# A change to a kernel

A Trainium2 kernel in raw Bass. Each change is traced through the code before it is run; then its result is given, and at the end why.

## The inputs

The reference program's inputs, by name, type and shape:

~~~text
x: float32 [32, 128, 512]
ctx_2048: float32 [32, 128, 512]
L0_attn_Wq: float32 [512, 512]
L0_attn_Wk: float32 [512, 512]
L0_attn_Wv: float32 [512, 512]
L0_attn_Wo: float32 [512, 512]
L0_xattn_gamma: float32 []
L0_ffn_w1: float32 [2048, 512]
L0_ffn_b1: float32 [2048]
L0_ffn_ln_g: float32 [2048]
L0_ffn_ln_b: float32 [2048]
L0_ffn_w2: float32 [512, 2048]
L0_ffn_b2: float32 [512]
~~~

## The kernel

This version passes the check below. Parts that the changes do not touch are left out, as marked.

~~~python
from contextlib import ExitStack
import concourse.bass as bass
import numpy as np
from concourse import mybir
F32 = mybir.dt.float32
F32R = mybir.dt.float32r
BF16 = mybir.dt.bfloat16
ALU = mybir.AluOpType
ACT = mybir.ActivationFunctionType
AX = mybir.AxisListType
P = 128
S = 128
D = 512
KC = D // P
NH = 16
DH = D // NH
HPC = P // DH
XH = 8
XD = S // XH
F = 2048
FC = F // P
EPS = 1e-5
MASKED = -1e30
PARTS = 3
X_PARTS = ((0, 3), (48, 2), (80, 1))
C_PARTS = (0, 0, 0, 1, 1, 2)
STACK = XD * len(C_PARTS)
ROWS = STACK + PARTS
# ... lines 29 to 41 stand in the diff
        wo_lo = sb("wo_lo", [P, KC, D], F32R)
        ident = sb("ident", [P, P])
        ident_b = sb("ident_b", [P, P], BF16)
        mask4 = sb("mask4", [P, HPC, P], BF16)
        cos = sb("cos", [P, DH])
        sin = sb("sin", [P, DH])
        xT = sb("xT", [P, D])
        xT_hi = sb("xT_hi", [P, KC, P], F32R)
        xT_lo = sb("xT_lo", [P, KC, P], F32R)
# ... lines 51 to 53 left out
        q_rot = sb("q_rot", [P, D])
        k_sin = sb("k_sin", [P, D])
        k_cos = sb("k_cos", [P, D])
        k_rot = sb("k_rot", [P, D])
        v1 = sb("v1", [P, NH, DH + 1])
        qT = sb("qT", [P, KC, P])
        kT = sb("kT", [P, KC, HPC, P])
        smax = sb("smax", [P, NH])
        prob = sb("prob", [P, NH, P])
        probT = sb("probT", [P, NH, P])
        rden = sb("rden", [P, NH])
# ... lines 65 to 67 left out
        x1_sum = sb("x1_sum", [P, D])
        bn = sb("bn", [P, 6])
        mv = sb("mv", [P, 2])
        vare = sb("vare", [P, 1])
        neg_half = sb("neg_half", [P, 1])
        rstd = sb("rstd", [P, 1])
        x1 = sb("x1", [P, D])
        x1_part = sb("x1_part", [P, PARTS, D], BF16)
        x1_rest = sb("x1_rest", [P, D])
        c_in = sb("c_in", [P, D])
        c_part = sb("c_part", [P, PARTS, D], BF16)
# ... lines 79 to 85 stand in the diff
        pool_const = sem("pool_const")
        xT_ld = sem("xT_ld")
        x_ld = sem("x_ld")
        c_ld = sem("c_ld")
# ... lines 90 to 95 stand in the diff
        v_done = sem("v_done")
        q_rope = sem("q_rope")
        k_rope = sem("k_rope")
        tr_done = sem("tr_done")
        trT_done = sem("trT_done")
        score_done = sem("score_done")
        smax_done = sem("smax_done")
        sub_done = sem("sub_done")
        exp_done = sem("exp_done")
        pT_done = sem("pT_done")
        pT_act = sem("pT_act")
        pT_dve = sem("pT_dve")
        av_done = sem("av_done")
        rden_done = sem("rden_done")
        o_done = sem("o_done")
        oT_done = sem("oT_done")
        oT_hi_done = sem("oT_hi_done")
# ... lines 113 to 174 stand in the diff
        @block.gpsimd
        def _(pool):
            pool.memset(neg_half[:, :], -0.5).then_inc(pool_const, 1)
            def copy(out, in_):
                pool.sem_inc(pool_passed, 1)
# ... lines 180 to 186 stand in the diff
                pool.tensor_tensor(xT_lo[:, :, :], xT[:, :].rearrange("p (c n) -> p c n", c=KC),
# ... lines 188 to 195 stand in the diff
                for e in range(2):
                    pool.tensor_tensor(s3[:, :, e:DH:2], q3[:, :, 1 - e:DH:2],
                                       sin[:, e:DH:2].unsqueeze(1).broadcast_to([P, NH, DH // 2]),
                                       ALU.mult).then_inc(q_rope, 1)
                pool.tensor_tensor(r3, q3, cos[:, :].unsqueeze(1).broadcast_to([P, NH, DH]),
                                   ALU.mult).then_inc(q_rope, 1)
                pool.wait_ge(q_rope, 4 * b + 3)
                pool.tensor_tensor(q_rot[:, :], q_rot[:, :], q_sin[:, :], ALU.add).then_inc(q_rope, 1)
            def split3(src, part, rest, s, b):
                copy(part[:, 0, :], src).then_inc(s, 1)
                pool.wait_ge(s, 4 * b + 1)
                pool.tensor_tensor(rest, src, part[:, 0, :], ALU.subtract).then_inc(s, 1)
                pool.wait_ge(s, 4 * b + 2)
                copy(part[:, 1, :], rest).then_inc(s, 1)
# ... lines 210 to 219 stand in the diff
                pool.tensor_scalar(x1[:, :], x1_sum[:, :], mv[:, 0:1], rstd[:, 0:1], ALU.subtract,
                                   ALU.mult).then_inc(x1_done, 1)
                pool.wait_ge(x1_done, b + 1)
# ... lines 223 to 315 stand in the diff
            dve.memset(v1[:, :, :].rearrange("p h d -> p (h d)"), 1.0).then_inc(rden_done, 1)
            for n in range(4):
# ... lines 318 to 328 stand in the diff
                for e in range(2):
                    dve.tensor_tensor(s3[:, :, e:DH:2], k3[:, :, 1 - e:DH:2],
                                      sin[:, e:DH:2].unsqueeze(1).broadcast_to([P, NH, DH // 2]),
                                      ALU.mult).then_inc(k_rope, 1)
                dve.tensor_tensor(c3, k3, cos[:, :].unsqueeze(1).broadcast_to([P, NH, DH]),
                                  ALU.mult).then_inc(k_rope, 1)
                dve.wait_ge(k_rope, 4 * b + 4)
                dve.tensor_tensor(k_rot[:, :], k_cos[:, :], k_sin[:, :], ALU.add).then_inc(k_rope, 1)
            def out_low(b):
# ... lines 338 to 399 stand in the diff
                n = 0
                for a, b in ((a_hi, b_hi), (a_hi, b_lo), (a_lo, b_hi)):
                    for c in range(KC):
# ... lines 403 to 483 stand in the diff
    with ExitStack() as ctx:
        def sb(name, shape, dt=F32):
            return ctx.enter_context(nc.sbuf_tensor("b_" + name, shape, dt))
        def sem(name):
            return ctx.enter_context(nc.semaphore("b_" + name))
        xs = [[sb(f"xs{p}{g}", [ROWS, XG, D], BF16) for g in range(2)] for p in range(2)]
        cs = [[sb(f"cs{p}{g}", [ROWS, XG, D], BF16) for g in range(2)] for p in range(2)]
        ident = sb("ident", [P, P])
        cT_in = sb("cT_in", [P, KC, S])
        vT = [sb(f"vT{p}", [P, KC, XH, 2 * XD]) for p in range(2)]
        prob = [sb(f"prob{i}", [P, D]) for i in range(8)]
        smax = [sb(f"smax{g}", [P, XG * KC]) for g in range(2)]
# ... lines 496 to 501 left out
        rden = sb("rden", [P, XH * D // P])
# ... lines 503 to 506 left out
        const_ld = sem("const_ld")
# ... lines 508 to 511 left out
        score_done = sem("score_done")
        exp_done = sem("exp_done")
# ... lines 514 to 518 left out
        av_done = sem("av_done")
# ... lines 520 to 522 left out
        rden_done = sem("rden_done")
# ... lines 524 to 609 left out
            def values(s, p, first=False):
                b = 2 * s + p
                pool.wait_ge(cT_ld, 16 * b + 16)
                if not first:
                    pool.wait_ge(av_done, XH * (b - 1))
                pool.sem_inc(pool_passed, 1)
                pool.tensor_scalar(vT[p][:, :, :, 0:XD], cT_in[:, :, :].rearrange("p c (h d) -> p c h d", h=XH),
                                   1.0, 0.0, ALU.mult, ALU.add).then_inc(vT_done, 1)
# ... lines 618 to 625 left out
            def step(s, p, first, last):
                store_max(s, p, 1)
                if not last:
                    values(*after(s, p), first=first)
                    store_max(*after(s, p), 0)
# ... lines 631 to 641 left out
            def step(t, first, second=False):
                for n in range(XH):
                    for j in range(XG):
                        u = XG * n + j
                        act.wait_ge(score_done, UNITS * t + u + 1)
                        if j == 0 and not (first and n < 2):
                            act.wait_ge(av_done, XH * t + n - 1)
                        act.activation(prob[u % 8][:, :], e_ps[u % 2][:, :], ACT.Exp, scale=0.25).then_inc(
                            exp_done, 1)
                    if n == 1 and not first:
                        copy_heads(t - 1, 1, first=second)
                    if n == 5:
                        copy_heads(t, 0, first=first)
# ... lines 655 to 696 left out
            def step(s, p, first, second, last):
                t = 2 * s + p
                for n in range(XH):
                    if not last:
                        for j in range(XG):
                            unit_max(t + 1, XG * n + j)
                    if n == 0:
                        split_max(s, p, 1, first=first)
                    if n == 4 and not last:
                        split_max(*after(s, p), 0)
                    if n == 5 and not first:
                        reciprocals(t - 1, first=second)
# ... lines 709 to 777 left out
def feed_forward(nc, NB, t_in, scratch, stage, w_ld, out):
    N1 = F // D
    with ExitStack() as ctx:
        def sb(name, shape, dt=F32):
            return ctx.enter_context(nc.sbuf_tensor("c_" + name, shape, dt))
        def sem(name):
            return ctx.enter_context(nc.semaphore("c_" + name))
# ... lines 785 to 791 left out
        ident_b = sb("ident_b", [P, P], BF16)
# ... lines 793 to 799 left out
        rden = sb("rden", [P, D])
        x1 = sb("x1", [P, D])
# ... lines 802 to 852 left out
        const_ld = sem("const_ld")
# ... lines 854 to 901 left out
        out_st = sem("out_st")
        pool_passed = sem("pool_passed")
# ... lines 904 to 920 stand in the diff
                         (b1[:, :], t_in["b1"].partition_broadcast(P)),
                         (ln_g[:, :], t_in["ln_g"].partition_broadcast(P)),
                         (ln_b[:, :], t_in["ln_b"].partition_broadcast(P)),
                         (b2[:, :], t_in["b2"].partition_broadcast(P))):
                sp.dma_start(c, d).then_inc(const_ld, 16)
            def step(t, on):
                if on(0):
                    if later(t):
                        sp.wait_ge(x2_sum_done, t)
                    src = scratch["heads"][bass.ds(t * (2 * P), 2 * P), :].rearrange(
                        "(h r) q -> h r q", r=2 * XD)[:, 0:XD, :]
                    sp.dma_start(head[:, :], src).then_inc(up_ld, 16)
                    src = scratch["rden"][bass.ds(t * XH, XH), :].unsqueeze(1).broadcast_to([XH, XD, D])
                    sp.dma_start(rden[:, :], src).then_inc(up_ld, 16)
                    sp.dma_start(x1[:, :], rows(scratch["x1"], t)).then_inc(up_ld, 16)
                if on(1):
                    sp.wait_ge(x2_done, t)
                    sp.dma_start(rows(scratch["x2"], t - 1), x2[:, :]).then_inc(x2_st, 16)
                if on(5):
                    b = t - 5
                    sp.wait_ge(x2_st, 16 * b + 16)
                    if later(b):
                        sp.wait_ge(y_sum_done, b)
                    sp.dma_start(x2_again[:, :], rows(scratch["x2"], b)).then_inc(x2_again_ld, 16)
# ... lines 945 to 951 stand in the diff
        def _(pool):
            pool.memset(neg_half[:, :], -0.5).then_inc(pool_const, 1)
            pool.memset(magic[:, :], ROUND).then_inc(pool_const, 1)
            def clip(m):
                for c in range(KC):
                    part = stage[m][:, c * F:(c + 1) * F]
                    pool.wait_ge(w_scaled, KC * m + c + 1)
                    pool.tensor_scalar(part, part, ROUND - 1.0, ROUND + 1.0, ALU.max, ALU.min).then_inc(w_clipped, 1)
            def x2_norm(b):
# ... lines 961 to 970 left out
                pool.tensor_scalar(x2[:, :], x2_sum[:, :], up_mv[:, 0:1], up_rstd[:, 0:1], ALU.subtract,
                                   ALU.mult).then_inc(x2_done, 1)
# ... lines 973 to 1005 left out
            def gain(b):
                pool.wait_ge(norm_done, b + 1)
                pool.tensor_tensor(h_norm[:, :], h_norm[:, :], ln_g[:, :], ALU.mult).then_inc(gain_done, 1)
# ... lines 1009 to 1021 left out
                if on(2):
                    gain(t - 2)
            pool.wait_ge(pool_const, 2)
# ... lines 1025 to 1031 stand in the diff
            act.wait_ge(w_ld, 32)
            for c in range(KC):
                if c:
                    act.wait_ge(w_abs_done, c)
                act.activation(h_square[:, :], stage[1][:, c * F:(c + 1) * F], ACT.Abs,
                               accum_out=w_abs[:, 1, c:c + 1]).then_inc(w_abs_done, 1)
            def scale(m):
                act.wait_ge(w_red, 3 * m + 7)
                for c in range(KC):
                    part = stage[m][:, c * F:(c + 1) * F]
                    act.activation(part, part, ACT.Identity, bias=magic[:, 0:1],
                                   scale=w_scale[:, m:m + 1]).then_inc(w_scaled, 1)
# ... lines 1044 to 1056 left out
            def normalise(b):
                act.wait_ge(mid_bias_done, b + 1)
                if later(b):
                    act.wait_ge(h_ln_done, b)
                act.activation(h_norm[:, :], h_act[:, :], ACT.Identity, bias=mid_bias[:, 0:1],
                               scale=mid_rstd[:, 0:1]).then_inc(norm_done, 1)
# ... lines 1063 to 1082 left out
            def hq_transposed(b):
                for g in range(2):
# ... lines 1085 to 1087 left out
                    act.activation(hqT[:, 8 * g:8 * g + 8, :], hqT_ps[g][:, :].rearrange("p (c n) -> p c n", c=8),
                                   ACT.Copy).then_inc(hqT_done, 1)
            def step(t, on):
# ... lines 1091 to 1094 left out
                if on(2):
                    normalise(t - 2)
# ... lines 1097 to 1102 left out
                if on(0):
                    xq_transposed(t)
                if on(3):
# ... lines 1106 to 1112 stand in the diff
            for c in range(KC):
                dve.tensor_reduce(w_abs[:, 0, c:c + 1], stage[0][:, c * F:(c + 1) * F], AX.X, ALU.add,
                                  apply_absolute_value=True).then_inc(w_red, 1)
            def mean(m):
# ... lines 1117 to 1119 left out
                dve.tensor_reduce(w_sum[:, m:m + 1], w_abs[:, m, :], AX.X, ALU.add).then_inc(w_red, 1)
                dve.wait_ge(w_tot, m + 1)
                dve.tensor_scalar(w_mean[:, m:m + 1], y_ps[:, m:m + 1], 1.0 / (D * F), EPS, ALU.mult,
                                  ALU.max).then_inc(w_red, 1)
                dve.wait_ge(w_red, 3 * m + 6)
                dve.reciprocal(w_scale[:, m:m + 1], w_mean[:, m:m + 1]).then_inc(w_red, 1)
            def unshift(m):
                dst = (w1 if m == 0 else w2)[:, :, :].rearrange("p a b -> p (a b)")
                for c in range(KC):
                    dve.wait_ge(w_clipped, KC * m + c + 1)
                    dve.tensor_scalar(dst[:, c * F:(c + 1) * F], stage[m][:, c * F:(c + 1) * F], -ROUND, None,
                                      ALU.add).then_inc(w_done, 1)
# ... lines 1132 to 1202 left out
            def residual(b):
                dve.wait_ge(y_done, b + 1)
                dve.wait_ge(x2_again_ld, 16 * b + 16)
                if later(b):
                    dve.wait_ge(result_done, b)
                dve.tensor_tensor(y_sum[:, :], y[:, :], x2_again[:, :], ALU.add).then_inc(y_sum_done, 1)
# ... lines 1209 to 1233 left out
            def step(t, on):
# ... lines 1235 to 1267 left out
                if on(5):
                    residual(t - 5)
# ... lines 1270 to 1276 left out
                    quantise_h(t - 4)
            mean(0)
# ... lines 1279 to 1285 stand in the diff
            for m in range(2):
                pe.wait_ge(w_red, 3 * m + 5)
                pe.matmul(y_ps[:, m:m + 1], ones[:, :], w_sum[:, m:m + 1], start=True, stop=True).then_inc(w_tot, 1)
            def transpose_h(b, g):
                pe.wait_ge(hq_done, b + 1)
                if later(b):
                    pe.wait_ge(hqT_done, 2 * b - 1 + g)
                for c in range(8):
                    at = (8 * g + c) * P
                    last = pe.transpose(hqT_ps[g][:, c * P:(c + 1) * P], hq[:, at:at + P], ident_b[:, :])
# ... lines 1296 to 1323 left out
            def step(t, on):
                if on(3):
                    transpose_h(t - 3, 0)
                if on(0):
                    transpose_x2(t)
                if on(3):
                    transpose_h(t - 3, 1)
                if on(0):
# ... lines 1332 to 1338 stand in the diff
    x1 = dram("scratch_x1", [NB * P, D])
    x2 = dram("scratch_x2", [NB * P, D])
    x_part = dram("scratch_x_part", [NB * PARTS * P, D], BF16)
    c_part = dram("scratch_c_part", [NB * PARTS * P, D], BF16)
    heads = dram("scratch_heads", [NB * 2 * P, D])
    rden = dram("scratch_rden", [NB * XH, D])
    per_part = rden.rearrange("r (c q) -> (r c) q", q=XH * D // P)
    self_attention(nc, NB, t_in, {"x1": x1, "x_part": x_part, "c_part": c_part})
    with ExitStack() as ctx:
        stage = [ctx.enter_context(nc.sbuf_tensor(f"stage{m}", [P, KC * F], F32)) for m in range(2)]
        w_ld = ctx.enter_context(nc.semaphore("w_ld"))
# ... lines 1350 to 1366 left out
def kernel(**inputs):
# ... lines 1368 to 1370 left out
    x, ctx = a["x"], a["ctx_2048"]
    NB = x.shape[0]
# ... lines 1373 to 1387 left out
    t_in = {k[3:]: nc.dram_tensor(k, v.shape, mybir.dt.from_np(v.dtype), kind="ExternalInput").ap()
            for k, v in arrays.items()}
    for k in ("ident_b", "mask"):
        t_in[k] = t_in[k].bitcast(BF16)
# ... lines 1392 to 1395 left out
~~~

## The check

Each version is built for the chip and then run in the instruction-level simulator with its race detector on. The run must end, and the outputs must be finite and agree with the reference within bounds. A version can fail by a data race, a semaphore race, a deadlock, NaN or inf, wrong values, a read of memory that it has not written, or a refusal by the build. The simulator fills memory that was never written with NaN and refuses most reads of bytes that still belong to an earlier tile.

## Change 1, to the kernel above

~~~diff
--- before.py
+++ after.py
@@ -29,13 +29,24 @@
 ROUND = 12582912.0
 def rows(ap, b, n=P):
     return ap[bass.ds(b * n, n), :]
+def later(b):
+    return not (isinstance(b, int) and b == 0)
+def pipeline(eng, NB, depth, step, weights=None):
+    for t in range(depth + 1):
+        step(t, lambda k: k <= t)
+        if weights and t == 1:
+            weights()
+    with eng.Fori(depth + 1, NB) as t:
+        step(t, lambda k: True)
+    for t in range(NB, NB + depth):
+        step(t, lambda k: t - k < NB)
 def self_attention(nc, NB, t_in, scratch):
     with ExitStack() as ctx:
         def sb(name, shape, dt=F32):
             return ctx.enter_context(nc.sbuf_tensor("a_" + name, shape, dt))
         def sem(name):
             return ctx.enter_context(nc.semaphore("a_" + name))
-        stage = sb("stage", [P, KC, D])
+        stage = [sb(f"stage{n}", [P, KC, D]) for n in range(4)]
         w_hi = sb("w_hi", [P, KC, 3 * D], F32R)
         w_lo = sb("w_lo", [P, KC, 3 * D], F32R)
         wo_hi = sb("wo_hi", [P, KC, D], F32R)
@@ -79,7 +90,7 @@
         c_rest = sb("c_rest", [P, D])
         bank = [ctx.enter_context(nc.psum_tensor(f"a_bank{i}", [P, D], F32)) for i in range(8)]
         v_ps, q_ps, k_ps, o_ps = bank[4], bank[5], bank[6], bank[7]
-        w_ld = sem("w_ld")
+        w_ld = [sem(f"w_ld{n}") for n in range(4)]
         const_ld = sem("const_ld")
         w_hi_done = sem("w_hi_done")
         w_lo_done = sem("w_lo_done")
@@ -90,6 +101,7 @@
         x1_st = sem("x1_st")
         part_st = sem("part_st")
         cpart_st = sem("cpart_st")
+        xT_hi_done = sem("xT_hi_done")
         xT_split = sem("xT_split")
         proj_done = sem("proj_done")
         q_raw_done = sem("q_raw_done")
@@ -113,62 +125,66 @@
         oT_lo_done = sem("oT_lo_done")
         out_done = sem("out_done")
         sum_done = sem("sum_done")
-        bn_done = sem("bn_done")
-        mv_done = sem("mv_done")
-        vare_done = sem("vare_done")
+        stat_done = sem("stat_done")
         rstd_done = sem("rstd_done")
         x1_done = sem("x1_done")
         x1_split = sem("x1_split")
         c_split = sem("c_split")
-        xT_hi_done = sem("xT_hi_done")
         pool_passed = sem("pool_passed")
         dve_passed = sem("dve_passed")
+        CONSTS = 4 + HPC
         block = ctx.enter_context(nc.Block())
         @block.sync
         def _(sp):
+            def load_weight(n, w):
+                sp.dma_start(stage[n][:, :, :], t_in[w]).then_inc(w_ld[n], 16)
+            def step(t, on):
+                if on(0):
+                    if later(t):
+                        sp.wait_ge(xT_split, t)
+                    sp.dma_start(xT[:, :], rows(t_in["xT"], t)).then_inc(xT_ld, 16)
+                if on(1):
+                    b = t - 1
+                    if later(b):
+                        sp.wait_ge(sum_done, b)
+                    sp.dma_start(x[:, :], rows(t_in["x"], b)).then_inc(x_ld, 16)
+                if on(3):
+                    b = t - 3
+                    sp.wait_ge(x1_done, b + 1)
+                    sp.dma_start(rows(scratch["x1"], b), x1[:, :]).then_inc(x1_st, 16)
+                    sp.wait_ge(x1_split, 4 * b + 4)
+                    for j in range(PARTS):
+                        dst = scratch["x_part"][bass.ds(b * PARTS * P + j * P, P), :]
+                        sp.dma_start(dst.rearrange("(d h) q -> h d q", h=XH), x1_part[:, j, :]).then_inc(
+                            part_st, 16)
+                if on(2):
+                    b = t - 2
+                    sp.wait_ge(c_split, 4 * b + 4)
+                    for j in range(PARTS):
+                        dst = scratch["c_part"][bass.ds(b * PARTS * P + j * P, P), :]
+                        sp.dma_start(dst.rearrange("(d h) q -> h d q", h=XH), c_part[:, j, :]).then_inc(
+                            cpart_st, 16)
+                if on(1):
+                    b = t - 1
+                    if later(b):
+                        sp.wait_ge(c_split, 4 * b)
+                    sp.dma_start(c_in[:, :], rows(t_in["ctx"], b)).then_inc(c_ld, 16)
+            load_weight(0, "wqT")
+            step(0, lambda k: k == 0)
             for c, d in ((ident[:, :], t_in["ident"]), (ident_b[:, :], t_in["ident_b"]), (cos[:, :], t_in["cos"]),
                          (sin[:, :], t_in["sin"])):
                 sp.dma_start(c, d).then_inc(const_ld, 16)
             for h in range(HPC):
                 sp.dma_start(mask4[:, h, :], t_in["mask"]).then_inc(const_ld, 16)
-            for n, w in enumerate((t_in["wqT"], t_in["wkT"], t_in["wvT"], t_in["woT"])):
-                if n:
-                    sp.wait_ge(w_lo_done, n)
-                sp.dma_start(stage[:, :, :], w).then_inc(w_ld, 16)
-                if n < 2:
-                    if n:
-                        sp.wait_ge(xT_split, n)
-                    sp.dma_start(xT[:, :], rows(t_in["xT"], n)).then_inc(xT_ld, 16)
-            sp.dma_start(c_in[:, :], rows(t_in["ctx"], 0)).then_inc(c_ld, 16)
-            def stores(b):
-                sp.wait_ge(x1_done, b + 1)
-                sp.dma_start(rows(scratch["x1"], b), x1[:, :]).then_inc(x1_st, 16)
-                sp.wait_ge(x1_split, 4 * b + 4)
-                for j in range(PARTS):
-                    dst = scratch["x_part"][bass.ds(b * PARTS * P + j * P, P), :]
-                    sp.dma_start(dst.rearrange("(d h) q -> h d q", h=XH), x1_part[:, j, :]).then_inc(part_st, 16)
-            def step(t, ahead=2):
-                first = isinstance(t, int) and t == 0
-                if not first:
-                    sp.wait_ge(sum_done, t)
-                sp.dma_start(x[:, :], rows(t_in["x"], t)).then_inc(x_ld, 16)
-                if ahead > 1:
-                    sp.wait_ge(xT_split, t + 2)
-                    sp.dma_start(xT[:, :], rows(t_in["xT"], t + 2)).then_inc(xT_ld, 16)
-                if not first:
-                    stores(t - 1)
-                sp.wait_ge(c_split, 4 * t + 4)
-                for j in range(PARTS):
-                    dst = scratch["c_part"][bass.ds(t * PARTS * P + j * P, P), :]
-                    sp.dma_start(dst.rearrange("(d h) q -> h d q", h=XH), c_part[:, j, :]).then_inc(cpart_st, 16)
-                if ahead > 0:
-                    sp.dma_start(c_in[:, :], rows(t_in["ctx"], t + 1)).then_inc(c_ld, 16)
-            step(0)
-            with sp.Fori(1, NB - 2) as t:
-                step(t)
-            step(NB - 2, ahead=1)
-            step(NB - 1, ahead=0)
-            stores(NB - 1)
+            load_weight(1, "wkT")
+            load_weight(2, "wvT")
+            load_weight(3, "woT")
+            for t in range(1, 4):
+                step(t, lambda k: k <= t)
+            with sp.Fori(4, NB) as t:
+                step(t, lambda k: True)
+            for t in range(NB, NB + 3):
+                step(t, lambda k: t - k < NB)
             sp.wait_ge(x1_st, 16 * NB)
             sp.wait_ge(part_st, 16 * PARTS * NB)
             sp.wait_ge(cpart_st, 16 * PARTS * NB)
@@ -180,7 +196,7 @@
                 return pool.tensor_scalar(out, in_, 1.0, 0.0, ALU.mult, ALU.add)
             def split_xT(b):
                 pool.wait_ge(xT_ld, 16 * b + 16)
-                if not (isinstance(b, int) and b == 0):
+                if later(b):
                     pool.wait_ge(proj_done, 3 * b)
                 copy(xT_hi[:, :, :], xT[:, :].rearrange("p (c n) -> p c n", c=KC)).then_inc(xT_hi_done, 1)
                 pool.wait_ge(xT_hi_done, b + 1)
@@ -188,8 +204,8 @@
                                    xT_hi[:, :, :].bitcast(F32), ALU.subtract).then_inc(xT_split, 1)
             def rope_q(b):
                 pool.wait_ge(q_raw_done, b + 1)
-                if not (isinstance(b, int) and b == 0):
-                    pool.wait_ge(tr_done, 2 * b - 1)
+                if later(b):
+                    pool.wait_ge(tr_done, 2 * b)
                 q3 = q_raw[:, :].rearrange("p (h d) -> p h d", h=NH)
                 s3 = q_sin[:, :].rearrange("p (h d) -> p h d", h=NH)
                 r3 = q_rot[:, :].rearrange("p (h d) -> p h d", h=NH)
@@ -210,10 +226,12 @@
                 pool.wait_ge(s, 4 * b + 3)
                 pool.tensor_tensor(part[:, 2, :], rest, part[:, 1, :], ALU.subtract).then_inc(s, 1)
             def norm_x1(b):
-                pool.wait_ge(vare_done, b + 1)
+                pool.wait_ge(stat_done, 3 * b + 3)
+                if later(b):
+                    pool.wait_ge(x1_done, b)
                 pool.tensor_tensor(rstd[:, :], vare[:, :], neg_half[:, :], ALU.pow).then_inc(rstd_done, 1)
                 pool.wait_ge(rstd_done, b + 1)
-                if not (isinstance(b, int) and b == 0):
+                if later(b):
                     pool.wait_ge(x1_st, 16 * b)
                     pool.wait_ge(part_st, 16 * PARTS * b)
                 pool.sem_inc(pool_passed, 1)
@@ -223,93 +241,88 @@
                 split3(x1[:, :], x1_part, x1_rest[:, :], x1_split, b)
             def split_ctx(b):
                 pool.wait_ge(c_ld, 16 * b + 16)
-                if not (isinstance(b, int) and b == 0):
+                if later(b):
                     pool.wait_ge(cpart_st, 16 * PARTS * b)
                 split3(c_in[:, :], c_part, c_rest[:, :], c_split, b)
+            def step(t, on):
+                if on(2):
+                    split_ctx(t - 2)
+                if on(0):
+                    split_xT(t)
+                    rope_q(t)
+                if on(2):
+                    norm_x1(t - 2)
             pool.wait_ge(pool_const, 1)
-            pool.wait_ge(const_ld, 16 * (4 + HPC))
-            split_xT(0)
-            rope_q(0)
-            split_xT(1)
-            rope_q(1)
-            split_xT(2)
-            split_ctx(0)
-            def step(t, rope=True, xT_too=True):
-                norm_x1(t - 1)
-                if rope:
-                    rope_q(t + 1)
-                if xT_too:
-                    split_xT(t + 2)
-                split_ctx(t)
-            with pool.Fori(1, NB - 2) as t:
-                step(t)
-            step(NB - 2, xT_too=False)
-            step(NB - 1, rope=False, xT_too=False)
-            norm_x1(NB - 1)
+            pool.wait_ge(const_ld, 16 * CONSTS)
+            pipeline(pool, NB, 2, step)
         @block.scalar
         def _(act):
             for n in range(4):
-                act.wait_ge(w_ld, 16 * n + 16)
+                act.wait_ge(w_ld[n], 16)
                 dst = w_hi[:, :, n * D:(n + 1) * D] if n < 3 else wo_hi[:, :, :]
-                act.activation(dst, stage[:, :, :], ACT.Copy).then_inc(w_hi_done, 1)
+                act.activation(dst, stage[n][:, :, :], ACT.Copy).then_inc(w_hi_done, 1)
             def query(b):
                 act.wait_ge(proj_done, 3 * b + 1)
-                if not (isinstance(b, int) and b == 0):
+                if later(b):
                     act.wait_ge(q_rope, 4 * b)
                 act.activation(q_raw[:, :], q_ps[:, :], ACT.Copy).then_inc(q_raw_done, 1)
             def values(b):
                 act.wait_ge(proj_done, 3 * b + 3)
-                if not (isinstance(b, int) and b == 0):
+                if later(b):
                     act.wait_ge(av_done, 2 * b)
                 else:
                     act.wait_ge(rden_done, 1)
                 act.activation(v1[:, :, 0:DH], v_ps[:, :].rearrange("p (h d) -> p h d", h=NH),
                                ACT.Copy).then_inc(v_done, 1)
-            def transposed(t):
-                act.wait_ge(tr_done, 2 * t + 1)
-                act.activation(qT[:, :, :], q_ps[:, :].rearrange("p (c n) -> p c n", c=KC),
-                               ACT.Copy).then_inc(trT_done, 1)
-                act.wait_ge(tr_done, 2 * t + 2)
+            def k_transposed(b):
+                act.wait_ge(tr_done, 2 * b + 1)
+                if later(b):
+                    act.wait_ge(score_done, 4 * b)
                 for j in range(HPC):
                     lo, hi = DH * j, DH * (j + 1)
                     last = act.activation(kT[lo:hi, :, j, :],
                                           k_ps[lo:hi, :].rearrange("p (c n) -> p c n", c=KC), ACT.Copy)
                 last.then_inc(trT_done, 1)
-            def probabilities(t):
-                for g in range(2):
-                    act.wait_ge(sub_done, 4 * t + 2 * g + 2)
-                    act.activation(prob[:, 8 * g:8 * g + 8, :], prob[:, 8 * g:8 * g + 8, :], ACT.Exp,
-                                   scale=float(1.0 / np.sqrt(np.float32(DH)))).then_inc(exp_done, 1)
-            def prob_transposed(t):
-                for g in range(2):
-                    act.wait_ge(pT_done, 4 * t + g + 1)
-                    if g == 0 and not (isinstance(t, int) and t == 0):
-                        act.wait_ge(av_done, 2 * t)
-                    act.activation(probT[:, 4 * g:4 * g + 4, :], bank[g][:, :].rearrange("p (h n) -> p h n", h=4),
-                                   ACT.Copy).then_inc(pT_act, 1)
+            def q_transposed(b):
+                act.wait_ge(tr_done, 2 * b + 2)
+                act.activation(qT[:, :, :], q_ps[:, :].rearrange("p (c n) -> p c n", c=KC),
+                               ACT.Copy).then_inc(trT_done, 1)
+            def exponentials(b, g):
+                act.wait_ge(sub_done, 4 * b + 2 * g + 2)
+                act.activation(prob[:, 8 * g:8 * g + 8, :], prob[:, 8 * g:8 * g + 8, :], ACT.Exp,
+                               scale=float(1.0 / np.sqrt(np.float32(DH)))).then_inc(exp_done, 1)
+            def prob_transposed(b, g):
+                act.wait_ge(pT_done, 4 * b + g + 1)
+                if g == 0 and later(b):
+                    act.wait_ge(av_done, 2 * b)
+                act.activation(probT[:, 4 * g:4 * g + 4, :], bank[g][:, :].rearrange("p (h n) -> p h n", h=4),
+                               ACT.Copy).then_inc(pT_act, 1)
             def out_high(b):
                 act.wait_ge(oT_done, b + 1)
-                if not (isinstance(b, int) and b == 0):
+                if later(b):
                     act.wait_ge(out_done, b)
                 act.activation(oT_hi[:, :, :], o_ps[:, :].rearrange("p (c n) -> p c n", c=KC),
                                ACT.Copy).then_inc(oT_hi_done, 1)
-            query(0)
-            values(0)
-            def step(t, before=True, after=True):
-                if before:
+            def step(t, on):
+                if on(0):
+                    query(t)
+                if on(1):
+                    exponentials(t - 1, 1)
+                if on(0):
+                    k_transposed(t)
+                if on(1):
+                    prob_transposed(t - 1, 0)
+                if on(0):
+                    q_transposed(t)
+                if on(1):
+                    prob_transposed(t - 1, 1)
+                if on(0):
+                    values(t)
+                if on(1):
                     out_high(t - 1)
-                transposed(t)
-                probabilities(t)
-                if after:
-                    query(t + 1)
-                prob_transposed(t)
-                if after:
-                    values(t + 1)
-            step(0, before=False)
-            with act.Fori(1, NB - 1) as t:
-                step(t)
-            step(NB - 1, after=False)
-            out_high(NB - 1)
+                if on(0):
+                    exponentials(t, 0)
+            pipeline(act, NB, 1, step)
         @block.vector
         def _(dve):
             dve.memset(kT[:, :, :, :].rearrange("p c j n -> p (c j n)"), 0.0).then_inc(k_rope, 1)
@@ -318,11 +331,11 @@
                 dve.wait_ge(w_hi_done, n + 1)
                 hi, lo = ((w_hi[:, :, n * D:(n + 1) * D], w_lo[:, :, n * D:(n + 1) * D]) if n < 3
                           else (wo_hi[:, :, :], wo_lo[:, :, :]))
-                dve.tensor_tensor(lo, stage[:, :, :], hi.bitcast(F32), ALU.subtract).then_inc(w_lo_done, 1)
+                dve.tensor_tensor(lo, stage[n][:, :, :], hi.bitcast(F32), ALU.subtract).then_inc(w_lo_done, 1)
             def rope_k(b):
                 dve.wait_ge(proj_done, 3 * b + 2)
-                if not (isinstance(b, int) and b == 0):
-                    dve.wait_ge(tr_done, 2 * b)
+                if later(b):
+                    dve.wait_ge(tr_done, 2 * b - 1)
                 k3 = k_ps[:, :].rearrange("p (h d) -> p h d", h=NH)
                 s3 = k_sin[:, :].rearrange("p (h d) -> p h d", h=NH)
                 c3 = k_cos[:, :].rearrange("p (h d) -> p h d", h=NH)
@@ -338,62 +351,75 @@
                 dve.wait_ge(oT_hi_done, b + 1)
                 dve.tensor_tensor(oT_lo[:, :, :], o_ps[:, :].rearrange("p (c n) -> p c n", c=KC),
                                   oT_hi[:, :, :].bitcast(F32), ALU.subtract).then_inc(oT_lo_done, 1)
-            def shifted(t):
-                for g in range(4):
-                    s3 = bank[g][:, :].rearrange("p (h n) -> p h n", h=4)
-                    dve.wait_ge(score_done, 4 * t + g + 1)
-                    dve.tensor_reduce(smax[:, 4 * g:4 * g + 4], s3, AX.X, ALU.max).then_inc(smax_done, 1)
-                    dve.wait_ge(smax_done, 4 * t + g + 1)
-                    if g == 0 and not (isinstance(t, int) and t == 0):
-                        dve.wait_ge(pT_done, 4 * t)
-                    dve.tensor_tensor(prob[:, 4 * g:4 * g + 4, :], s3,
-                                      smax[:, 4 * g:4 * g + 4].unsqueeze(2).broadcast_to([P, 4, P]),
-                                      ALU.subtract).then_inc(sub_done, 1)
+            def maxima(b, g):
+                dve.wait_ge(score_done, 4 * b + g + 1)
+                dve.tensor_reduce(smax[:, 4 * g:4 * g + 4], bank[g][:, :].rearrange("p (h n) -> p h n", h=4), AX.X,
+                                  ALU.max).then_inc(smax_done, 1)
+            def shift(b, g):
+                dve.wait_ge(smax_done, 4 * b + g + 1)
+                if later(b):
+                    dve.wait_ge(pT_done, 4 * b - 3 + g)
+                dve.tensor_tensor(prob[:, 4 * g:4 * g + 4, :], bank[g][:, :].rearrange("p (h n) -> p h n", h=4),
+                                  smax[:, 4 * g:4 * g + 4].unsqueeze(2).broadcast_to([P, 4, P]),
+                                  ALU.subtract).then_inc(sub_done, 1)
             def residual(b):
                 dve.wait_ge(out_done, b + 1)
                 dve.wait_ge(x_ld, 16 * b + 16)
-                if not (isinstance(b, int) and b == 0):
+                if later(b):
                     dve.wait_ge(x1_done, b)
                 dve.tensor_tensor(x1_sum[:, :], v_ps[:, :], x[:, :], ALU.add).then_inc(sum_done, 1)
+            def statistics(b):
                 dve.wait_ge(sum_done, b + 1)
-                dve.bn_stats(bn[:, :], x1_sum[:, :]).then_inc(bn_done, 1)
-                dve.wait_ge(bn_done, b + 1)
+                dve.bn_stats(bn[:, :], x1_sum[:, :]).then_inc(stat_done, 1)
+                dve.wait_ge(stat_done, 3 * b + 1)
                 dve.sem_inc(dve_passed, 1)
-                dve.bn_aggr(mv[:, :], bn[:, :]).then_inc(mv_done, 1)
-                dve.wait_ge(mv_done, b + 1)
-                dve.tensor_scalar(vare[:, :], mv[:, 1:2], EPS, None, ALU.add).then_inc(vare_done, 1)
-            def prob_transposed(t):
-                for g in range(2, 4):
-                    dve.wait_ge(pT_done, 4 * t + g + 1)
-                    dve.tensor_copy(probT[:, 4 * g:4 * g + 4, :],
-                                    bank[g][:, :].rearrange("p (h n) -> p h n", h=4)).then_inc(pT_dve, 1)
-            def normalise(t):
-                for g, av in enumerate((o_ps, bank[0])):
-                    a3 = av[:, 0:8 * (DH + 1)].rearrange("p (h d) -> p h d", h=8)
-                    dve.wait_ge(av_done, 2 * t + g + 1)
-                    dve.reciprocal(rden[:, 8 * g:8 * g + 8], a3[:, :, DH]).then_inc(rden_done, 1)
-                    dve.wait_ge(rden_done, 2 * t + g + 2)
-                    dve.tensor_tensor(o[:, 8 * g:8 * g + 8, :], a3[:, :, 0:DH],
-                                      rden[:, 8 * g:8 * g + 8].unsqueeze(2).broadcast_to([P, 8, DH]),
-                                      ALU.mult).then_inc(o_done, 1)
-            dve.wait_ge(const_ld, 16 * (4 + HPC))
-            rope_k(0)
-            def step(t, before=True, after=True):
-                if before:
+                dve.bn_aggr(mv[:, :], bn[:, :]).then_inc(stat_done, 1)
+                dve.wait_ge(stat_done, 3 * b + 2)
+                dve.tensor_scalar(vare[:, :], mv[:, 1:2], EPS, None, ALU.add).then_inc(stat_done, 1)
+            def prob_transposed(b, g):
+                dve.wait_ge(pT_done, 4 * b + g + 1)
+                if g == 2 and later(b):
+                    dve.wait_ge(av_done, 2 * b - 1)
+                dve.tensor_copy(probT[:, 4 * g:4 * g + 4, :],
+                                bank[g][:, :].rearrange("p (h n) -> p h n", h=4)).then_inc(pT_dve, 1)
+            def normalise(b, g):
+                av = (o_ps, bank[0])[g]
+                a3 = av[:, 0:8 * (DH + 1)].rearrange("p (h d) -> p h d", h=8)
+                dve.wait_ge(av_done, 2 * b + 2 - g)
+                dve.reciprocal(rden[:, 8 * g:8 * g + 8], a3[:, :, DH]).then_inc(rden_done, 1)
+                dve.wait_ge(rden_done, 2 * b + 3 - g)
+                if later(b):
+                    dve.wait_ge(oT_done, b)
+                dve.tensor_tensor(o[:, 8 * g:8 * g + 8, :], a3[:, :, 0:DH],
+                                  rden[:, 8 * g:8 * g + 8].unsqueeze(2).broadcast_to([P, 8, DH]),
+                                  ALU.mult).then_inc(o_done, 1)
+            def step(t, on):
+                if on(0):
+                    rope_k(t)
+                if on(1):
+                    prob_transposed(t - 1, 2)
+                    prob_transposed(t - 1, 3)
+                    normalise(t - 1, 1)
+                    normalise(t - 1, 0)
+                if on(0):
+                    maxima(t, 0)
+                    shift(t, 0)
+                if on(1):
                     out_low(t - 1)
-                shifted(t)
-                if before:
+                if on(0):
+                    maxima(t, 1)
+                    maxima(t, 2)
+                    shift(t, 1)
+                    shift(t, 2)
+                if on(1):
                     residual(t - 1)
-                if after:
-                    rope_k(t + 1)
-                prob_transposed(t)
-                normalise(t)
-            step(0, before=False)
-            with dve.Fori(1, NB - 1) as t:
-                step(t)
-            step(NB - 1, after=False)
-            out_low(NB - 1)
-            residual(NB - 1)
+                if on(0):
+                    maxima(t, 3)
+                    shift(t, 3)
+                if on(1):
+                    statistics(t - 1)
+            dve.wait_ge(const_ld, 16 * CONSTS)
+            pipeline(dve, NB, 1, step)
         @block.tensor
         def _(pe):
             def triple(out, a_hi, a_lo, b_hi, b_lo):
@@ -403,81 +429,104 @@
                         last = pe.matmul(out, a[:, c, :], b[:, c, :], start=(n == 0), stop=(n == 3 * KC - 1))
                         n += 1
                 return last
-            def projections(b):
-                pe.wait_ge(xT_split, b + 1)
-                for n, (ps, at) in enumerate(((q_ps, 0), (k_ps, 1), (v_ps, 2))):
-                    if isinstance(b, int) and b == 0:
-                        pe.wait_ge(w_lo_done, at + 1)
-                    elif n < 2:
-                        pe.wait_ge(trT_done, 2 * b - 1 + n)
-                    elif not (isinstance(b, int) and b == 1):
+            def project(b, n):
+                ps = (q_ps, k_ps, v_ps)[n]
+                if n == 0:
+                    pe.wait_ge(xT_split, b + 1)
+                if not later(b):
+                    pe.wait_ge(w_lo_done, n + 1)
+                if n < 2 and later(b):
+                    pe.wait_ge(trT_done, 2 * b - n)
+                if n == 2 and later(b):
+                    if isinstance(b, int) and b == 1:
+                        pe.wait_ge(v_done, 1)
+                    else:
                         pe.wait_ge(sum_done, b - 1)
+                cols = slice(n * D, (n + 1) * D)
+                triple(ps[:, :], xT_hi, xT_lo, w_hi[:, :, cols], w_lo[:, :, cols]).then_inc(proj_done, 1)
+            def transpose(b, src, dst, ready, at):
+                pe.wait_ge(ready, at)
+                for c in range(KC):
+                    last = pe.transpose(dst[:, c * P:(c + 1) * P], src[:, c * P:(c + 1) * P], ident[:, :])
+                last.then_inc(tr_done, 1)
+            def scores(b, c):
+                if c == 0:
+                    pe.wait_ge(trT_done, 2 * b + 2)
+                if later(b):
+                    if c < 2:
+                        pe.wait_ge(pT_act, 2 * b - 1 + c)
                     else:
-                        pe.wait_ge(v_done, 1)
-                    cols = slice(at * D, (at + 1) * D)
-                    triple(ps[:, :], xT_hi, xT_lo, w_hi[:, :, cols], w_lo[:, :, cols]).then_inc(proj_done, 1)
-            def transposes(t):
-                pe.wait_ge(q_rope, 4 * t + 4)
-                for c in range(KC):
-                    last = pe.transpose(q_ps[:, c * P:(c + 1) * P], q_rot[:, c * P:(c + 1) * P], ident[:, :])
-                last.then_inc(tr_done, 1)
-                pe.wait_ge(k_rope, 4 * t + 5)
-                for c in range(KC):
-                    last = pe.transpose(k_ps[:, c * P:(c + 1) * P], k_rot[:, c * P:(c + 1) * P], ident[:, :])
-                last.then_inc(tr_done, 1)
-            def scores(t):
-                pe.wait_ge(trT_done, 2 * t + 2)
-                for c in range(KC):
-                    pe.matmul(bank[c][:, :], qT[:, c, :], kT[:, c, :, :].rearrange("p j n -> p (j n)"),
-                              start=True, stop=False)
-                    pe.matmul(bank[c][:, :], ident_b[:, :], mask4[:, :, :].rearrange("p j n -> p (j n)"),
-                              start=False, stop=True).then_inc(score_done, 1)
-            def out_transposes(b):
+                        pe.wait_ge(pT_dve, 2 * b - 3 + c)
+                    if c == 0:
+                        pe.wait_ge(o_done, 2 * b - 1)
+                pe.matmul(bank[c][:, :], qT[:, c, :], kT[:, c, :, :].rearrange("p j n -> p (j n)"),
+                          start=True, stop=False)
+                pe.matmul(bank[c][:, :], ident_b[:, :], mask4[:, :, :].rearrange("p j n -> p (j n)"),
+                          start=False, stop=True).then_inc(score_done, 1)
+            def transpose_out(b):
                 pe.wait_ge(o_done, 2 * b + 2)
                 for c in range(KC):
                     last = pe.transpose(o_ps[:, c * P:(c + 1) * P],
                                         o[:, c * HPC:(c + 1) * HPC, :].rearrange("p h d -> p (h d)"), ident[:, :])
                 last.then_inc(oT_done, 1)
-            def out_projection(b, before_v):
+            def out_projection(b):
                 pe.wait_ge(oT_hi_done, b + 1)
                 pe.wait_ge(oT_lo_done, b + 1)
-                pe.wait_ge(v_done, before_v)
+                if isinstance(b, int) and b == NB - 1:
+                    pe.wait_ge(v_done, NB)
+                else:
+                    pe.wait_ge(v_done, b + 2)
+                if not later(b):
+                    pe.wait_ge(w_lo_done, 4)
                 triple(v_ps[:, :], oT_hi, oT_lo, wo_hi, wo_lo).then_inc(out_done, 1)
-            def attend(t):
-                for g in range(4):
-                    pe.wait_ge(exp_done, 2 * t + g // 2 + 1)
-                    for h in range(4 * g, 4 * g + 4):
-                        last = pe.transpose(bank[g][:, (h % 4) * P:(h % 4 + 1) * P], prob[:, h, :], ident[:, :])
-                    last.then_inc(pT_done, 1)
-                pe.wait_ge(v_done, t + 1)
-                for g, av in enumerate((o_ps, bank[0])):
-                    pe.wait_ge(pT_act, 2 * t + 2)
-                    if g:
-                        pe.wait_ge(pT_dve, 2 * t + 2)
-                    for h in range(8):
-                        last = pe.matmul(av[:, h * (DH + 1):(h + 1) * (DH + 1)], probT[:, 8 * g + h, :],
-                                         v1[:, 8 * g + h, :], start=True, stop=True)
-                    last.then_inc(av_done, 1)
-            pe.wait_ge(const_ld, 16 * (4 + HPC))
-            projections(0)
-            def step(t, before=True, after=True):
-                if before:
-                    out_transposes(t - 1)
-                transposes(t)
-                scores(t)
-                if before:
-                    out_projection(t - 1, t + 1)
-                if after:
-                    projections(t + 1)
-                attend(t)
-            step(0, before=False)
-            step(1)
-            with pe.Fori(2, NB - 1) as t:
-                step(t)
-            step(NB - 1, after=False)
-            out_transposes(NB - 1)
-            pe.wait_ge(w_lo_done, 4)
-            out_projection(NB - 1, NB)
+            def transpose_prob(b, g):
+                pe.wait_ge(exp_done, 2 * b + g // 2 + 1)
+                for h in range(4 * g, 4 * g + 4):
+                    last = pe.transpose(bank[g][:, (h % 4) * P:(h % 4 + 1) * P], prob[:, h, :], ident[:, :])
+                last.then_inc(pT_done, 1)
+            def attend(b, g):
+                av = (o_ps, bank[0])[g]
+                if g:
+                    pe.wait_ge(v_done, b + 1)
+                    pe.wait_ge(pT_dve, 2 * b + 2)
+                    pe.wait_ge(pT_act, 2 * b + 1)
+                else:
+                    pe.wait_ge(pT_act, 2 * b + 2)
+                    if later(b):
+                        pe.wait_ge(oT_lo_done, b)
+                for h in range(8):
+                    last = pe.matmul(av[:, h * (DH + 1):(h + 1) * (DH + 1)], probT[:, 8 * g + h, :],
+                                     v1[:, 8 * g + h, :], start=True, stop=True)
+                last.then_inc(av_done, 1)
+            def step(t, on):
+                if on(1):
+                    project(t - 1, 1)
+                if on(2):
+                    for g in range(4):
+                        transpose_prob(t - 2, g)
+                if on(1):
+                    transpose(t - 1, k_rot, k_ps, k_rope, 4 * (t - 1) + 5)
+                    transpose(t - 1, q_rot, q_ps, q_rope, 4 * (t - 1) + 4)
+                    project(t - 1, 2)
+                if on(2):
+                    attend(t - 2, 1)
+                    attend(t - 2, 0)
+                if on(1):
+                    scores(t - 1, 0)
+                if on(2):
+                    transpose_out(t - 2)
+                if on(1):
+                    scores(t - 1, 1)
+                if on(0):
+                    project(t, 0)
+                if on(1):
+                    scores(t - 1, 2)
+                if on(2):
+                    out_projection(t - 2)
+                if on(1):
+                    scores(t - 1, 3)
+            pe.wait_ge(const_ld, 16 * CONSTS)
+            pipeline(pe, NB, 2, step)
 def cross_attention(nc, NB, t_in, scratch, ffn_stage, ffn_ld):
     XG = XH // 2
     UNITS = XH * KC
@@ -904,17 +953,6 @@
         dve_passed = sem("dve_passed")
         CONSTS = 6
         block = ctx.enter_context(nc.Block())
-        def later(b):
-            return not (isinstance(b, int) and b == 0)
-        def pipeline(eng, depth, step, weights=None):
-            for t in range(depth + 1):
-                step(t, lambda k: k <= t)
-                if weights and t == 1:
-                    weights()
-            with eng.Fori(depth + 1, NB) as t:
-                step(t, lambda k: True)
-            for t in range(NB, NB + depth):
-                step(t, lambda k: t - k < NB)
         @block.sync
         def _(sp):
             for c, d in ((ones[:, :], t_in["ones"]), (ident_b[:, :], t_in["ident_b"]),
@@ -945,7 +983,7 @@
                 if on(6):
                     sp.wait_ge(result_done, t - 5)
                     sp.dma_start(rows(out, t - 6), result[:, :]).then_inc(out_st, 16)
-            pipeline(sp, 6, step)
+            pipeline(sp, NB, 6, step)
             sp.wait_ge(out_st, 16 * NB)
             sp.wait_ge(x2_st, 16 * NB)
         @block.gpsimd
@@ -1025,7 +1063,7 @@
             clip(0)
             clip(1)
             pool.wait_ge(const_ld, 16 * CONSTS)
-            pipeline(pool, 5, step)
+            pipeline(pool, NB, 5, step)
         @block.scalar
         def _(act):
             act.wait_ge(pool_const, 2)
@@ -1106,7 +1144,7 @@
                     hq_transposed(t - 3)
             scale(0)
             scale(1)
-            pipeline(act, 3, step)
+            pipeline(act, NB, 3, step)
         @block.vector
         def _(dve):
             dve.wait_ge(w_ld, 32)
@@ -1279,7 +1317,7 @@
             mean(1)
             unshift(0)
             dve.wait_ge(const_ld, 16 * CONSTS)
-            pipeline(dve, 5, step, weights=lambda: unshift(1))
+            pipeline(dve, NB, 5, step, weights=lambda: unshift(1))
         @block.tensor
         def _(pe):
             pe.wait_ge(const_ld, 16 * CONSTS)
@@ -1332,7 +1370,7 @@
                     multiply_up(t)
                 if on(3):
                     multiply_down(t - 3)
-            pipeline(pe, 3, step)
+            pipeline(pe, NB, 3, step)
 def decoder_layer(nc, NB, t_in, out):
     def dram(name, shape, dt=F32):
         return nc.dram_tensor(name, shape, dt, kind="Internal").ap()
~~~

### Trace

1. The hunks in order.
   - `later` and `pipeline` move to module level.
   - `stage` becomes four buffers and `w_ld` four semaphores.
   - `stat_done` replaces `bn_done`, `mv_done` and `vare_done`.
   - SP gets a `step(t, on)` of depth 3, pool depth 2, ACT and DVE depth 1, PE depth 2.
   - `rope_q` waits `2 * b` and `rope_k` waits `2 * b - 1`.
   - The attention functions are split per group. Heads 8–15 are attended first, into `bank[0]`.
   - Five feed-forward `pipeline` calls gain `NB`.

2. Space and names. One stage is 4·512·4 = 8 KiB per partition, so growth is 24 KiB. The big items are four stages 32, weights 64, `kT`, `prob` and `probT` 24, and the rest near 50 KiB. That is about 170 of roughly 208 usable. All five feed-forward calls pass `NB`, and no printed line uses the three deleted semaphores.

3. Weights. ACT waits `w_ld[n]` for 16, writes hi and increments `w_hi_done`. DVE waits `n + 1` and reads `stage[n]`. No stage is reused, so the removed `w_lo_done` wait on SP guarded nothing that remains. `project(0, n)` waits `w_lo_done, n + 1`, and `out_projection(0)` waits 4. One DMA per `w_ld[n]` leaves no shared count.

4. Projection counts on PE.
   - t=0 does `project(0,0)`, t=1 `(0,1),(0,2),(1,0)`, t=2 `(1,1),(1,2),(2,0)`. So `proj_done` is 3b+1, 3b+2, 3b+3 for q, k, v, as `query`, `rope_k` and `values` assume.
   - `split_xT(b)` waits 3b, all three reads of the previous `xT_hi`/`xT_lo`.
   - SP reloads `xT` after `xT_split, t`, the last read of block t-1.

5. Is the swapped transpose order followed everywhere?
   - PE transposes k first: `tr_done` is 2b+1 for k and 2b+2 for q. `k_transposed` waits 2b+1, `q_transposed` 2b+2.
   - `rope_k(b)` waits 2b-1 (k of b-1) and `rope_q(b)` 2b (q of b-1).
   - `trT_done` follows: `project(b,0)` waits 2b, the read of `q_ps`; `project(b,1)` waits 2b-1, the read of `k_ps`.
   - `kT` is rewritten only after `score_done, 4 * b`, and `qT` after that on the same queue. Every user agrees.

6. Bank 0 has the most owners.
   - `scores(b,0)` writes it, and `maxima` and `shift` read it.
   - `transpose_prob(b,0)` waits `exp_done` 2b+1, which follows `sub_done` 4b+2.
   - ACT copies it out, and `attend(b,1)` waits `pT_act` 2b+1.
   - DVE `normalise(b,1)` reads it, incrementing `o_done` to 2b+1.
   - `scores(b+1,0)` waits `o_done, 2 * b - 1` with b+1, so 2b+1. The Trainium skill's PSUM page says two engines on one bank and quadrant collide without arbitration; here each handover has a wait.
   - Banks 1–3: `pT_act` 2b for c=1, `pT_dve` 2b-1 and 2b for c=2, 3. These are the last readers of block b-1.

7. Banks 4 and 7.
   - `project(1,2)` waits `v_done` 1. `project(b,2)` for b≥2 waits `sum_done` b-1, which is `residual(b-2)`, the reader of the last output projection there.
   - `out_projection(b)` waits `v_done` b+2, so `values(b+1)` has read; the last block waits NB, and that b is an int in the tail.
   - `o_ps` passes from `attend(b,0)` to `normalise`, then to `transpose_out` (`o_done` 2b+2), then to ACT and DVE. `attend(b+1,0)` waits `oT_lo_done` b+1, and `out_low` itself waits `oT_hi_done`.

8. Does attending g=1 first break the counts? `av_done` is 2b+1 for g=1 and 2b+2 for g=0; `normalise` waits 2b+2-g. `rden_done` starts at 1 from the memset of `v1`, so 2b+2 then 2b+3 match `2 * b + 3 - g`. DVE's copy of group 2 waits `av_done` 2b-1, the reader of heads 8–15; ACT waits 2b. `values(b)` waits 2b for `v1`.

9. Softmax buffers. `shift(b,g)` waits `pT_done` 4b-3+g, exactly `transpose_prob(b-1,g)`. DVE issues maxima 0, 1, 2, 3 and shifts 0, 1, 2, 3 in ascending order, so `4 * b + g + 1` names the right one. A same-engine read after write is not made safe by the DRAIN after each op on VectorE, by the Trainium skill's VectorE page; here each `shift` waits `smax_done`, `bn_stats` waits `sum_done` b+1, the two statistics after it wait `stat_done` 3b+1 and 3b+2, and the product waits `rden_done`.

10. Can DVE's `statistics(b)` overwrite `mv` or `vare` under pool's `norm_x1(b-1)`? `residual(b)` precedes it and waits `x1_done, b`, which is pool's last read of `mv`, `vare` and `x1_sum`. `x1` and `x1_part` wait `x1_st` 16b and `part_st` 48b, and `part_st` itself follows `x1_split` 4b. `o` waits `oT_done` b; `oT_hi` waits `out_done` b.

11. First trips for deadlock.
   - PE t=1: the k transpose needs `k_rope` 5 (memset 1 plus four), the q transpose `q_rope` 4. `project(1,0)` needs `xT_split` 2, available once `proj_done` is 3 from an earlier PE line.
   - PE t=2: `transpose_prob(0,2)` needs `exp_done` 2, from ACT step 1 after `query(1)`, whose `proj_done` 4 came at PE t=1. `attend(0,1)` needs ACT's `prob_transposed(0,0)`, behind `k_transposed(1)`, whose `tr_done` 3 comes earlier on PE. `scores(1,0)` needs `o_done` 1 and lets DVE pass `maxima(1,0)` to `out_low(0)`, which `out_projection(0)` needs.
   - DVE `residual(0)` sits after `maxima(1,2)` and before `maxima(1,3)`, matching PE's order of scores 2, projection, scores 3.

12. A middle trip on SP and pool. SP step t loads `xT(t)` before blocking on `sum_done` t-1. That sum needs `project(t,0)`, hence pool's `split_xT(t)` behind `split_ctx(t-2)`. Its `c_in(t-2)` and the previous stores were issued in SP step t-1. Pool's `norm_x1(t-2)` comes after `rope_q(t)`, and the x1 store it needs, block t-3, is in SP step t; that step's `sum_done` t-1 needs only `x1_done` t-2 from pool step t-1. No cycle forms.

13. Tail. PE does NB-1 scores at t=NB and its output projection at NB+1. ACT and DVE end at NB, pool at NB+1. SP at NB+2 stores x1(NB-1). DMA totals 16·NB, 48·NB and 48·NB match the final waits.

14. No fault emerges. The riskiest access is the rewriting of bank 0 by `scores(b, 0)`, closed by `pe.wait_ge(o_done, 2 * b - 1)`. Next is `v_ps`, closed by `sum_done` and `v_done`. The forecast is that the version should pass.

Verdict before the run: it passes the check (chance of passing: 88 in 100).

### Result

The version passed the check.

## Why change 1 passed

A near version failed with a semaphore race:

~~~text
SemaphoreRace: Activation (I-438) waits for semaphore $100 a_w_ld >= 16, which can be met by SP (I-52) (incremented it to 16) and also by SP (I-64) (incremented it to 64): on hardware the wait may pass after either.
~~~

From that version to this one:

~~~diff
--- before.py
+++ after.py
@@ -91,5 +91,5 @@
         bank = [ctx.enter_context(nc.psum_tensor(f"a_bank{i}", [P, D], F32)) for i in range(8)]
         v_ps, q_ps, k_ps, o_ps = bank[4], bank[5], bank[6], bank[7]
-        w_ld = sem("w_ld")
+        w_ld = [sem(f"w_ld{n}") for n in range(4)]
         const_ld = sem("const_ld")
         w_hi_done = sem("w_hi_done")
@@ -138,5 +138,5 @@
         def _(sp):
             def load_weight(n, w):
-                sp.dma_start(stage[n][:, :, :], t_in[w]).then_inc(w_ld, 16)
+                sp.dma_start(stage[n][:, :, :], t_in[w]).then_inc(w_ld[n], 16)
             def step(t, on):
                 if on(0):
@@ -259,5 +259,5 @@
         def _(act):
             for n in range(4):
-                act.wait_ge(w_ld, 16 * n + 16)
+                act.wait_ge(w_ld[n], 16)
                 dst = w_hi[:, :, n * D:(n + 1) * D] if n < 3 else wo_hi[:, :, :]
                 act.activation(dst, stage[n][:, :, :], ACT.Copy).then_inc(w_hi_done, 1)
~~~

The easiest place to break was the weight loads. The old SP loop issued load n only after `sp.wait_ge(w_lo_done, n)`, so one `w_ld` had one load outstanding at a time. The change drops that wait: `load_weight(1, "wkT")` to `load_weight(3, "woT")` follow each other with no wait between them, after load 0.

The line that keeps it right is `w_ld = [sem(f"w_ld{n}") for n in range(4)]`, with `.then_inc(w_ld[n], 16)` and `act.wait_ge(w_ld[n], 16)`. Each semaphore gets one increment of 16, so its wait has one meaning.

The near version differs only there, keeping four loads on one `w_ld`. Its message says the wait for `a_w_ld >= 16` can be met by I-52 (to 16) and also by I-64 (to 64). I-64 is likely the fourth load, since 4 × 16 = 64.

The deciding rule comes from the message and also from the Trainium skill's DMA page: a DMA's engines finish independently, so two DMAs in flight on one semaphore can fill a count before the first has landed. ACT could then read `stage[0]` early; not run on a chip.

The other handovers, such as bank 0 by `pe.wait_ge(o_done, 2 * b - 1)`, recount correctly.

The trace in hindsight. The forecast was right. Step 3 decided the risk that the near version exposes: "One DMA per `w_ld[n]` leaves no shared count". It did not spell out that the removed SP wait had also kept loads apart on the old shared count. Step 14 ranked bank 0 as riskiest; that handover holds.

Step 12 is false in "needs only `x1_done` t-2 from pool step t-1". `sum_done` t-1 also needs `project(t, 0)`, hence `xT_split` t+1 from pool step t, as the same step said earlier. No cycle follows, because `split_xT(t)` precedes `norm_x1(t-2)`.

The result settles the deadlock doubts of steps 11 to 13 for the simulated run; it settles nothing about the chip.

To carry over. When a change removes the wait between DMA loads so that several are in flight, check that each load whose arrival is awaited separately has its own semaphore; a partial count on a shared one does not name which load landed.
